# A change to a kernel

A Trainium2 kernel in raw Bass. Each change is traced through the code before it is run; then its result is given, and at the end why.

## The inputs

From the reference program:

~~~python
kernel_name = 'mk_gnn_preln_d1_gnn_r64_88fd55'
~~~

The reference program's inputs, by name, type and shape:

~~~text
x: float32 [50000, 256]
src: int32 [12500]
dst: int32 [12500]
L0_gnn_Wq: float32 [256, 256]
L0_gnn_Wk: float32 [256, 256]
L0_gnn_Wv: float32 [256, 256]
L0_gnn_Wo_w: float32 [256, 256]
L0_gnn_Wo_b: float32 [256]
L0_gnn_ln1_g: float32 [256]
L0_gnn_ln1_b: float32 [256]
L0_gnn_ln2_g: float32 [256]
L0_gnn_ln2_b: float32 [256]
L0_gnn_ffn_w1: float32 [256, 512]
L0_gnn_ffn_b1: float32 [512]
L0_gnn_ffn_w2: float32 [512, 256]
L0_gnn_ffn_b2: float32 [256]
~~~

## The kernel

This version passes the check below. Parts that the changes do not touch are left out, as marked.

~~~python
import numpy as np
import concourse.bass as bass
from concourse import mybir
from contextlib import ExitStack
N, E, D, H, F = 50000, 12500, 256, 8, 512
P = 128
KD = D // P
KF = F // P
HD = D // H
SCALE = HD ** -0.5
LN_EPS = 1e-5
SUM_EPS = 1e-8
GT = 4
GR = GT * P
EG = -(-E // GR)
EP = EG * GR
SC = P // H
SE = EP // SC
NG = -(-N // GR)
NFILL = 2 * EG
FR = -(-N // (P * NFILL))
NP = P * NFILL * FR
SKIP = 1 << 17
# ... lines 24 to 26 left out
ACT = mybir.ActivationFunctionType
ALU = mybir.AluOpType
AX = mybir.AxisListType
class Step:
    def __init__(self, c, i=None, unroll=1):
        self.c, self.i, self.unroll = c, i, unroll
    def __add__(self, d):
        return Step(self.c + d, self.i, self.unroll)
    def exists(self, n):
        return self.i is not None or 0 <= self.c < n
    def times(self, k, extra=0):
        return k * self.c + extra if self.i is None else self.i * (k * self.unroll) + (k * self.c + extra)
    def after(self, k):
        assert self.i is None or self.c >= k
        return self.c >= k
    def use(self, ring, k=1, extra=0):
        c = self.c // ring + 1
        return k * c + extra if self.i is None else self.i * (k * (self.unroll // ring)) + (k * c + extra)
# ... lines 45 to 52 left out
def hold(engine, semaphore, value, passed):
    engine.wait_ge(semaphore, value)
    engine.sem_inc(passed, 1)
def score_stage(nc, x, ends_cols, wq, wk, wv, wo_b, vt, score_dram, agg_dram):
    with ExitStack() as ctx:
        def sb(name, shape, dt=f32):
            return ctx.enter_context(nc.sbuf_tensor(name, shape, dt))
        def sem(name):
            return ctx.enter_context(nc.semaphore(name))
# ... lines 62 to 69 left out
        stats = sb("a_stats", [P, 2, 2, GT, 6])
        mv = sb("a_mv", [P, 2, 2, GT, 2])
        veps = sb("a_veps", [P, 2, 2, GT])
        rstd = sb("a_rstd", [P, 2, 2, GT])
        nmean = sb("a_nmean", [P, 2, 2, GT])
        nmr = sb("a_nmr", [P, 2, 2, GT])
# ... lines 76 to 83 left out
        T = ctx.enter_context(nc.psum_tensor("a_T", [P, KD, GR], f32))
        Q = ctx.enter_context(nc.psum_tensor("a_Q", [P, KD, GR], f32))
        K = ctx.enter_context(nc.psum_tensor("a_K", [P, KD, GR], f32))
        V0 = ctx.enter_context(nc.psum_tensor("a_V0", [P, GR], f32))
        S = ctx.enter_context(nc.psum_tensor("a_S", [P, GR], f32))
        V = [V0[:, :], K[:, 0, :]]
# ... lines 90 to 92 left out
        stats_done, mv_done, veps_done, rstd_done, nmr_done = (
            sem("a_stats_done"), sem("a_mv_done"), sem("a_veps_done"), sem("a_rstd_done"), sem("a_nmr_done"))
        h_done = [sem("a_hd_done"), sem("a_hs_done")]
        t_done = [sem("a_td_done"), sem("a_ts_done")]
        hi_done = [sem("a_hid_done"), sem("a_his_done")]
        lo_done = [sem("a_lod_done"), sem("a_los_done")]
# ... lines 99 to 102 left out
        passed, pool_passed = sem("a_passed"), sem("a_pool_passed")
        FIRST, LO, HI = -4, 2, 2 + (EG - 6) // 4 * 4
        with nc.Block() as block:
            @block.sync
            def _(sp):
                sp.dma_start(idx[:], ends_cols).then_inc(idx_in, 16)
                for raw, w in zip(w_raw, (wq, wk, wv)):
                    sp.dma_start(raw, w.rearrange("(k p) n -> p k n", p=P)).then_inc(w_in, 16)
                def step(s):
                    if s.exists(EG):
                        sp.wait_ge(s_out, s.times(1, 1))
                        sp.dma_start(score_dram[:, bass.ds(s.times(GR), GR)], score[s.c % 2][:])\
                          .then_inc(stored[s.c % 2], 16)
                pipeline(sp, 0, EG, LO, HI, 4, step)
                for r in range(2):
                    sp.wait_ge(stored[r], 16 * ((EG + 1 - r) // 2))
                sp.wait_ge(filled, 16 * NFILL)
            @block.gpsimd
            def _(pool):
# ... lines 122 to 133 left out
                def step(s):
                    g = s + 4
                    if g.exists(EG):
                        r = g.c % 4
                        for side in range(2):
                            if g.after(4):
                                pool.wait_ge(h_done[side], g.times(1, -3))
                        nc.gpsimd.tensor_copy(idx_now[g.c % 4][:], idx[:, bass.ds(g.times(2 * GT), 2 * GT)]).then_inc(idx_set, 1)
                        hold(pool, idx_set, g.times(1, 1), pool_passed)
                        for side in range(2):
                            for j in range(GT):
                                nc.gpsimd.indirect_dma_start(
                                    xg[side][r][:, j, :], None, x,
                                    bass.IndirectOffsetOnAxis(idx_now[g.c % 4][:, side * GT + j:side * GT + j + 1], 0),
                                ).then_inc(gathered[side][r], 16)
                    g = s + 2
                    if g.exists(EG):
                        r = g.c % 2
                        hold(pool, mv_done, g.times(1, 1), pool_passed)
                        nc.gpsimd.tensor_scalar(nmean[:, r], mv[:, r, :, :, 0], -1.0, 0.0, ALU.mult, ALU.add)
                        nc.gpsimd.tensor_scalar(veps[:, r], mv[:, r, :, :, 1], 1.0, LN_EPS, ALU.mult, ALU.add)\
                            .then_inc(veps_done, 1)
                        pool.wait_ge(veps_done, g.times(1, 1))
                        nc.gpsimd.tensor_tensor(rstd[:, r], veps[:, r], mhalf[:], ALU.pow).then_inc(rstd_done, 1)
                        pool.wait_ge(rstd_done, g.times(1, 1))
                        nc.gpsimd.tensor_tensor(nmr[:, r], nmean[:, r], rstd[:, r], ALU.mult)\
                            .then_inc(nmr_done, 1)
                pipeline(pool, FIRST, EG, LO, HI, 4, step)
            @block.vector
            def _(dve):
# ... lines 164 to 170 left out
                def step(s):
                    g = s + 2
                    if g.exists(EG):
                        r = g.c % 2
                        if g.after(2):
                            dve.wait_ge(nmr_done, g.times(1, -1))
                        for side in range(2):
                            dve.wait_ge(gathered[side][g.c % 4], g.use(4, 16 * GT))
                            for j in range(GT):
                                nc.vector.bn_stats(stats[:, r, side, j, :], xg[side][g.c % 4][:, j, :]).then_inc(stats_done, 1)
                        for side in range(2):
                            hold(dve, stats_done, g.times(2 * GT, (side + 1) * GT), passed)
                            for j in range(GT):
                                ins = nc.vector.bn_aggr(mv[:, r, side, j, :], stats[:, r, side, j, :])
                        ins.then_inc(mv_done, 1)
                    if s.exists(EG):
                        for c in range(KD):
                            dve.wait_ge(q_done, s.times(KD, c + 1))
                            dve.wait_ge(k_out, s.times(KD, c + 1))
                            if s.after(1):
                                dve.wait_ge(s_done, s.times(1))
                            nc.vector.tensor_tensor(prod[:, c, :], Q[:, c, :], ksb[:, c, :], ALU.mult)\
                                .then_inc(prod_done, 1)
                    g = s + 1
                    if g.exists(EG):
                        for side in range(2):
                            for c in range(KD):
                                dve.wait_ge(hi_done[side], g.times(KD, c + 1))
                                nc.vector.tensor_tensor(ht_lo[side][:, c, :], T[:, c, :],
                                                        ht_hi[side][:, c, :].bitcast(f32), ALU.subtract)\
                                    .then_inc(lo_done[side], 1)
                pipeline(dve, FIRST, EG, LO, HI, 4, step)
            @block.scalar
            def _(act):
                act.dma_start(bias_row[:], wo_b.broadcast_to([P, D])).then_inc(bias_in, 16)
                act.wait_ge(bias_in, 16)
                act.wait_ge(w_split, 3)
                table = agg_dram.rearrange("(n p r) d -> n p r d", n=NFILL, p=P)
                def step(s):
                    if s.exists(EG):
                        for n in range(NFILL // EG):
                            part = table[bass.ds(s.times(NFILL // EG, n), 1)].rearrange("o p r d -> (o p) r d")
                            act.dma_start(part, bias_row[:].rearrange("p (r d) -> p r d", r=1)
                                          .broadcast_to([P, FR, D])).then_inc(filled, 16)
                        for c in range(KD):
                            act.wait_ge(k_done, s.times(KD, c + 1))
                            if s.after(1):
                                act.wait_ge(prod_done, s.times(KD, c - 1))
                            nc.scalar.copy(ksb[:, c, :], K[:, c, :]).then_inc(k_out, 1)
                    g = s + 1
                    def high_part(side):
                        for c in range(KD):
                            act.wait_ge(t_done[side], g.times(1, 1))
                            nc.scalar.copy(ht_hi[side][:, c, :], T[:, c, :]).then_inc(hi_done[side], 1)
                    if g.exists(EG):
                        high_part(0)
                    if s.exists(EG):
                        for c in range(KD):
                            act.wait_ge(v_done, s.times(KD, c + 1))
                            nc.scalar.copy(vt[:, c, bass.ds(s.times(GR), GR)], V[c]).then_inc(v_out, 1)
                    if g.exists(EG):
                        high_part(1)
                    if s.exists(EG):
                        act.wait_ge(s_done, s.times(1, 1))
                        if s.after(2):
                            act.wait_ge(stored[s.c % 2], (s + -2).use(2, 16))
                        nc.scalar.mul(score[s.c % 2][:], S[0:H, :], SCALE).then_inc(s_out, 1)
                    g = s + 2
                    if g.exists(EG):
                        r = g.c % 2
                        act.wait_ge(nmr_done, g.times(1, 1))
                        act.wait_ge(rstd_done, g.times(1, 1))
                        for side in range(2):
                            if g.after(1):
                                act.wait_ge(t_done[side], g.times(1))
                            act.wait_ge(gathered[side][g.c % 4], g.use(4, 16 * GT))
                            for j in range(GT):
                                ins = nc.scalar.activation(h[side][:, j, :], xg[side][g.c % 4][:, j, :], ACT.Relu,
                                                           bias=nmr[:, r, side, j:j + 1], scale=rstd[:, r, side, j:j + 1])
                            ins.then_inc(h_done[side], 1)
                pipeline(act, FIRST, EG, LO, HI, 4, step)
            @block.tensor
            def _(pe):
# ... lines 254 to 261 left out
                def transpose(g, side):
                    pe.wait_ge(h_done[side], g.times(1, 1))
                    if side == 1:
                        pe.wait_ge(lo_done[0], g.times(KD, KD))
                    elif g.after(1):
                        pe.wait_ge(lo_done[1], g.times(KD))
                    for j in range(GT):
                        for k in range(KD):
                            ins = nc.tensor.transpose(T[:, k, j * P:(j + 1) * P],
                                                      h[side][:, j, k * P:(k + 1) * P], ident[:])
                    ins.then_inc(t_done[side], 1)
                def step(s):
                    g = s + 1
                    if s.exists(EG):
                        pe.wait_ge(lo_done[0], s.times(KD, KD))
                        if s.after(1):
                            pe.wait_ge(prod_done, s.times(KD))
                        for c in range(KD):
                            project(Q[:, c, :], 0, 0, c).then_inc(q_done, 1)
                        pe.wait_ge(lo_done[1], s.times(KD, KD))
                        if s.after(1):
                            pe.wait_ge(v_out, s.times(KD))
                        for c in range(KD):
                            project(K[:, c, :], 1, 1, c).then_inc(k_done, 1)
                    if g.exists(EG):
                        transpose(g, 0)
                    if s.exists(EG):
                        project(V[0], 2, 1, 0).then_inc(v_done, 1)
                        pe.wait_ge(k_out, s.times(KD, 1))
                        project(V[1], 2, 1, 1).then_inc(v_done, 1)
                    if g.exists(EG):
                        transpose(g, 1)
                    if s.exists(EG):
                        pe.wait_ge(prod_done, s.times(KD, KD))
                        if s.after(1):
                            pe.wait_ge(s_out, s.times(1))
                        for k in range(KD):
                            ins = nc.tensor.matmul(S[0:H, :], head_of[:, k, :], prod[:, k, :],
                                                   start=(k == 0), stop=(k == KD - 1))
                        ins.then_inc(s_done, 1)
                pipeline(pe, FIRST, EG, LO, HI, 4, step)
def softmax_stage(nc, dst_windows, score_dram, alpha_dram, cont_dram):
    with ExitStack() as ctx:
        def sb(name, shape, dt=f32):
            return ctx.enter_context(nc.sbuf_tensor(name, shape, dt))
        def sem(name):
            return ctx.enter_context(nc.semaphore(name))
# ... lines 309 to 318 left out
        row_ps = ctx.enter_context(nc.psum_tensor("b_row_ps", [P, 2, P], f32))
        col_ps = ctx.enter_context(nc.psum_tensor("b_col_ps", [P, 512], f32))
# ... lines 321 to 324 left out
        with nc.Block() as block:
            @block.gpsimd
            def _(pool):
                nc.gpsimd.memset(ident[:], 0.0).then_inc(consts, 1)
                nc.gpsimd.memset(one[:], 1.0).then_inc(consts, 1)
                pool.wait_ge(consts, 2)
                nc.gpsimd.affine_select(out=ident[:], in_=ident[:], compare_op=ALU.not_equal, fill=1.0, base=0,
                                        pattern=[[-1, P]], channel_multiplier=1).then_inc(consts, 1)
# ... lines 333 to 335 left out
                def done(ins):
                    n[0] += 1
                    ins.then_inc(dve_done, 1)
                    dve.wait_ge(dve_done, n[0])
# ... lines 340 to 370 left out
            @block.scalar
            def _(act):
                act.wait_ge(dve_done, marks["shifted"])
                nc.scalar.activation(weight[:], score[:], ACT.Exp).then_inc(exp_done, 1)
            @block.tensor
            def _(pe):
                pe.wait_ge(consts, 3)
                for number, (out, back) in enumerate(((fwd, 0), (run, 1), (fwd, 0), (run, 1))):
                    last = out[:, 0:1] if back else out[:, SE - 1:SE]
                    pe.wait_ge(dve_done, marks["scan", number])
                    nc.tensor.matmul(row_ps[0:1, 0, :], last, ident[:], start=True, stop=True)
                    nc.tensor.matmul(row_ps[0:1, 1, :], ends[:, back:back + 1], ident[:], start=True, stop=True)\
                        .then_inc(rows_done, 1)
                    pe.wait_ge(dve_done, marks["carry", number])
                    nc.tensor.matmul(col_ps[:, 0:1], carry[0:1, back:back + P], one[:], start=True, stop=True)\
                        .then_inc(col_done, 1)
            @block.sync
            def _(sp):
                sp.dma_start(score[:], score_dram.rearrange("h (c e) -> (h c) e", c=SC)).then_inc(loaded, 16)
                sp.dma_start(dst[:], dst_windows).then_inc(loaded, 16)
                sp.wait_ge(dve_done, marks["cont"])
                sp.dma_start(cont_dram.rearrange("o (c e) -> (o c) e", c=SC), cont[0:SC, 0:SE]).then_inc(stored, 16)
                sp.wait_ge(dve_done, marks["alpha"])
                sp.dma_start(alpha_dram.rearrange("h (c e) -> (h c) e", c=SC), weight[:]).then_inc(stored, 16)
                sp.wait_ge(stored, 32)
def message_stage(nc, dst_cols, next_cols, wo, wo_b, vt, alpha_dram, cont_dram, agg_dram):
    with ExitStack() as ctx:
        def sb(name, shape, dt=f32):
            return ctx.enter_context(nc.sbuf_tensor(name, shape, dt))
        def sem(name):
            return ctx.enter_context(nc.semaphore(name))
# ... lines 402 to 412 left out
        A = [ctx.enter_context(nc.psum_tensor(f"c_A{r}", [P, KD, GR], f32)) for r in range(2)]
        Y = [ctx.enter_context(nc.psum_tensor(f"c_Y{r}", [P, GT, D], f32)) for r in range(2)]
# ... lines 415 to 419 left out
        row_set, passed = sem("c_row_set"), sem("c_passed")
        FIRST, LO, HI = -1, 3, EG - 2
        with nc.Block() as block:
            @block.sync
            def _(sp):
                sp.dma_start(dst[:], dst_cols).then_inc(loaded, 16)
                sp.dma_start(nxt[:], next_cols).then_inc(loaded, 16)
                sp.dma_start(w[:], wo.rearrange("(k p) n -> p k n", p=P)).then_inc(loaded, 16)
                sp.dma_start(bias_row[:], wo_b.broadcast_to([P, D])).then_inc(loaded, 16)
                def step(s):
                    g = s + 1
                    if g.exists(EG):
                        r = g.c % 2
                        if g.after(2):
                            sp.wait_ge(total_done, g.times(KD, -KD))
                        sp.dma_start(alpha[r][:], alpha_dram[:, bass.ds(g.times(GR), GR)]).then_inc(group_in[r], 16)
                        sp.dma_start(cont[r][:], cont_dram[:, bass.ds(g.times(GR), GR)].broadcast_to([P, GR]))\
                          .then_inc(group_in[r], 16)
                pipeline(sp, FIRST, EG, LO, HI, 2, step)
            @block.tensor
            def _(pe):
                pe.wait_ge(consts, 3)
                pe.wait_ge(loaded, 64)
                def step(s):
                    g = s + 1
                    if g.exists(EG):
                        r = g.c % 2
                        pe.wait_ge(group_in[r], g.use(2, 32))
                        if g.after(2):
                            pe.wait_ge(msg_done, g.times(KD, -KD))
                        for c in range(KD):
                            nc.tensor.matmul(A[r][:, c, :], spread[:, c, :], alpha[r][:], start=True, stop=True)\
                                .then_inc(a_done, 1)
                    if s.exists(EG):
                        r = s.c % 2
                        pe.wait_ge(total_done, s.times(KD, KD))
                        if s.after(2):
                            pe.wait_ge(rows_done, s.times(1, -1))
                        for j in range(GT):
                            for k in range(KD):
                                ins = nc.tensor.matmul(Y[r][:, j, :], total[r][:, k, j * P:(j + 1) * P], w[:, k, :],
                                                       start=(k == 0), stop=(k == KD - 1))
                        ins.then_inc(y_done, 1)
                pipeline(pe, FIRST, EG, LO, HI, 2, step)
            @block.vector
            def _(dve):
                dve.wait_ge(loaded, 64)
                nc.vector.tensor_tensor(same[:], dst[:], nxt[:], ALU.is_equal).then_inc(same_done, 1)
                dve.wait_ge(same_done, 1)
                nc.vector.scalar_tensor_tensor(row_of[:], same[:], float(SKIP), dst[:], ALU.mult, ALU.add)\
                    .then_inc(index_done, 1)
                def step(s):
                    if s.exists(EG):
                        r = s.c % 2
                        dve.wait_ge(group_in[r], s.use(2, 32))
                        if s.after(2):
                            dve.wait_ge(y_done, s.times(1, -1))
                        for c in range(KD):
                            dve.wait_ge(a_done, s.times(KD, c + 1))
                            nc.vector.tensor_tensor(msg[r][:, c, :], A[r][:, c, :],
                                                    vt[:, c, bass.ds(s.times(GR), GR)], ALU.mult).then_inc(msg_done, 1)
                        for c in range(KD):
                            dve.wait_ge(msg_done, s.times(KD, c + 1))
                            if s.after(1):
                                dve.wait_ge(total_done, s.times(KD, c - 1))
                            before = total[1 - r][:, c, GR - 1:GR] if s.after(1) else 0.0
                            nc.vector.tensor_tensor_scan(total[r][:, c, :], cont[r][:], msg[r][:, c, :], before,
                                                         ALU.mult, ALU.add).then_inc(total_done, 1)
                    g = s + -1
                    if g.exists(EG):
                        r = g.c % 2
                        dve.wait_ge(y_done, g.times(1, 1))
                        if g.after(2):
                            dve.wait_ge(scattered[r], (g + -2).use(2, 16 * GT))
                        nc.vector.tensor_tensor(rows[r][:], Y[r][:], bias_row[:].rearrange("p (j d) -> p j d", j=1)
                                                .broadcast_to([P, GT, D]), ALU.add).then_inc(rows_done, 1)
                pipeline(dve, 0, EG + 1, LO, HI, 2, step)
            @block.gpsimd
            def _(pool):
                nc.gpsimd.memset(spread[:], 1.0).then_inc(consts, 1)
                pool.wait_ge(consts, 1)
                nc.gpsimd.affine_select(out=spread[:], in_=spread[:], compare_op=ALU.is_ge, fill=0.0, base=0,
                                        pattern=[[P, KD], [1, P]], channel_multiplier=-HD).then_inc(consts, 1)
                pool.wait_ge(consts, 2)
                nc.gpsimd.affine_select(out=spread[:], in_=spread[:], compare_op=ALU.is_ge, fill=0.0, base=HD - 1,
                                        pattern=[[-P, KD], [-1, P]], channel_multiplier=HD).then_inc(consts, 1)
                pool.wait_ge(index_done, 1)
                def step(s):
                    if s.exists(EG):
                        r = s.c % 2
                        pool.wait_ge(rows_done, s.times(1, 1))
                        nc.gpsimd.tensor_copy(row_now[r][:], row_of[:, bass.ds(s.times(GT), GT)]).then_inc(row_set, 1)
                        hold(pool, row_set, s.times(1, 1), passed)
                        for j in range(GT):
                            nc.gpsimd.indirect_dma_start(
                                agg_dram, bass.IndirectOffsetOnAxis(row_now[r][:, j:j + 1], 0),
                                rows[r][:, j, :], None, bounds_check=N - 1, oob_is_err=False,
                            ).then_inc(scattered[r], 16)
                pipeline(pool, 0, EG, LO, HI, 2, step)
                for r in range(2):
                    pool.wait_ge(scattered[r], 16 * GT * ((EG + 1 - r) // 2))
def node_stage(nc, x, given, w1, w2, out, agg_dram):
    with ExitStack() as ctx:
        def sb(name, shape, dt=f32):
            return ctx.enter_context(nc.sbuf_tensor(name, shape, dt))
        def sem(name):
            return ctx.enter_context(nc.semaphore(name))
        def psum(name, shape):
            return ctx.enter_context(nc.psum_tensor(name, shape, f32))
        XR, ZR = 8, 4
        w1_raw, w2_raw = sb("d_w1_raw", [P, KD, F]), sb("d_w2_raw", [P, KF, D])
        w1_hi, w1_lo = sb("d_w1_hi", [P, KD, F], f32r), sb("d_w1_lo", [P, KD, F], f32r)
        w2_hi, w2_lo = sb("d_w2_hi", [P, KF, D], f32r), sb("d_w2_lo", [P, KF, D], f32r)
        g1_col, b1_col, fb1_col = sb("d_g1_col", [P, KD]), sb("d_b1_col", [P, KD]), sb("d_fb1_col", [P, KF])
# ... lines 534 to 538 left out
        z = [sb(f"d_z{r}", [P, GT, D]) for r in range(ZR)]
        zn = [sb(f"d_zn{r}", [P, GT, D]) for r in range(2)]
        zt_hi, zt_lo = sb("d_zt_hi", [P, KD, GR], f32r), sb("d_zt_lo", [P, KD, GR], f32r)
        act_full = sb("d_act", [P, KF, GR])
        act_hi, act_lo = sb("d_act_hi", [P, KF, GR], f32r), sb("d_act_lo", [P, KF, GR], f32r)
        ut = sb("d_ut", [P, KD, GR])
        o = [sb(f"d_o{r}", [P, GT, D]) for r in range(2)]
        norm = {n: dict(stats=sb(f"d_stats_{n}", [P, 2, GT, 6]), mv=sb(f"d_mv_{n}", [P, 2, GT, 2]),
                        veps=sb(f"d_veps_{n}", [P, 2, GT]), rstd=sb(f"d_rstd_{n}", [P, 2, GT]),
                        nmean=sb(f"d_nmean_{n}", [P, 2, GT]), nmr=sb(f"d_nmr_{n}", [P, 2, GT]), stats_done=sem(f"d_stats_done_{n}"),
                        mv_done=sem(f"d_mv_done_{n}"), veps_done=sem(f"d_veps_done_{n}"),
                        rstd_done=sem(f"d_rstd_done_{n}"), nmr_done=sem(f"d_nmr_done_{n}")) for n in "xzy"}
        T, FF = psum("d_T", [P, KD, GR]), psum("d_F", [P, 2, GR])
        Y = [psum(f"d_Y{r}", [P, GT, D]) for r in range(2)]
        w_in, consts, prep, bias_ps = sem("d_w_in"), sem("d_consts"), sem("d_prep"), sem("d_bias_ps")
        x_in = [sem(f"d_x_in{r}") for r in range(XR)]
        b2_in = [sem(f"d_b2_in{r}") for r in range(XR)]
# ... lines 556 to 558 left out
        t_done, hi_done, lo_done = sem("d_t_done"), sem("d_hi_done"), sem("d_lo_done")
        f_done, gelu_done, ghi_done, glo_done = sem("d_f_done"), sem("d_gelu_done"), sem("d_ghi_done"), sem("d_glo_done")
        ut_done = sem("d_ut_done")
        ffn_done, centred, o_done = sem("d_ffn_done"), sem("d_centred"), sem("d_o_done")
        passed, pool_passed = sem("d_passed"), sem("d_pool_passed")
# ... lines 564 to 566 left out
                   (b2_wide, v["b2"].rearrange("o (j d) -> o j d", j=1).broadcast_to([P, GT, D])),
                   (res_col, v["fb2_col"]))
        N_IN = 16 * (2 + len(vectors))
        FIRST, LO, HI, LAST = -5, 4, NG - 6, NG + 1
        PREP = 8
        def rows_of(table, g):
            at = g.times(GR) if g.i is not None or g.c < NG - 1 else N - GR
            return table[bass.ds(at, GR), :].rearrange("(p j) d -> p j d", j=GT)
        with nc.Block() as block:
            @block.sync
            def _(sp):
                sp.dma_start(w1_raw[:], w1.rearrange("(k p) n -> p k n", p=P)).then_inc(w_in, 16)
                sp.dma_start(w2_raw[:], w2.rearrange("(k p) n -> p k n", p=P)).then_inc(w_in, 16)
                for to, of in vectors:
                    sp.dma_start(to[:], of).then_inc(w_in, 16)
                def step(s):
                    g = s + 5
                    if g.exists(NG):
                        if g.after(XR):
                            sp.wait_ge(o_done, g.times(1, 1 - XR))
                        sp.dma_start(xt[g.c % XR][:], rows_of(x, g)).then_inc(x_in[g.c % XR], 16)
                    g = s + -1
                    if g.exists(NG):
                        sp.wait_ge(o_done, g.times(1, 1))
                        if g.i is None and g.c == NG - 1:
                            sp.wait_ge(stored[(g.c - 1) % 2], (g + -1).use(2, 16))
                        sp.dma_start(rows_of(out, g), o[g.c % 2][:]).then_inc(stored[g.c % 2], 16)
                pipeline(sp, FIRST, LAST, LO, HI, 8, step)
                for r in range(2):
                    sp.wait_ge(stored[r], 16 * ((NG + 1 - r) // 2))
            @block.gpsimd
            def _(pool):
                nc.gpsimd.memset(ident[:], 0.0).then_inc(consts, 1)
                nc.gpsimd.memset(mhalf[:], -0.5).then_inc(consts, 1)
                pool.wait_ge(consts, 2)
                nc.gpsimd.affine_select(out=ident[:], in_=ident[:], compare_op=ALU.not_equal, fill=1.0, base=0,
                                        pattern=[[-1, P]], channel_multiplier=1).then_inc(consts, 1)
                pool.wait_ge(w_in, N_IN)
                def scales(n, g):
                    q, r = norm[n], g.c % 2
                    hold(pool, q["mv_done"], g.times(1, 1), pool_passed)
                    if n != "y":
                        nc.gpsimd.tensor_scalar(q["nmean"][:, r], q["mv"][:, r, :, 0], -1.0, 0.0, ALU.mult, ALU.add)
                    nc.gpsimd.tensor_scalar(q["veps"][:, r], q["mv"][:, r, :, 1], 1.0, LN_EPS, ALU.mult, ALU.add)\
                        .then_inc(q["veps_done"], 1)
                    pool.wait_ge(q["veps_done"], g.times(1, 1))
                    nc.gpsimd.tensor_tensor(q["rstd"][:, r], q["veps"][:, r], mhalf[:], ALU.pow)\
                        .then_inc(q["rstd_done"], 1)
                    if n != "y":
                        pool.wait_ge(q["rstd_done"], g.times(1, 1))
                        nc.gpsimd.tensor_tensor(q["nmr"][:, r], q["nmean"][:, r], q["rstd"][:, r], ALU.mult)\
                            .then_inc(q["nmr_done"], 1)
                def step(s):
                    g = s + 2
                    if g.exists(NG):
                        pool.wait_ge(h_done, g.times(1, 1))
                        pool.dma_start(z[g.c % ZR][:], rows_of(agg_dram, g), accum_op=ALU.add)\
                            .then_inc(agg_in[g.c % ZR], 16)
                        pool.dma_start(xt[g.c % XR][:], b2_wide[:], accum_op=ALU.add).then_inc(b2_in[g.c % XR], 16)
                    g = s + 3
                    if g.exists(NG):
                        scales("x", g)
                    g = s + -1
                    if g.exists(NG):
                        scales("y", g)
                    g = s + 2
                    if g.exists(NG):
                        scales("z", g)
                pipeline(pool, FIRST, LAST, LO, HI, 8, step)
            @block.vector
            def _(dve):
                n = [0]
                def done(ins):
                    n[0] += 1
                    ins.then_inc(prep, 1)
                    dve.wait_ge(prep, n[0])
# ... lines 643 to 650 left out
                done(nc.vector.tensor_tensor(w2_lo[:], w2_raw[:], w2_hi[:].bitcast(f32), ALU.subtract))
                done(nc.vector.tensor_tensor(res_col[:], res_col[:], b1_col[:], ALU.add))
                def statistics(name, g, t):
                    q, r = norm[name], g.c % 2
                    for j in range(GT):
                        nc.vector.bn_stats(q["stats"][:, r, j, :], t[:, j, :]).then_inc(q["stats_done"], 1)
                    hold(dve, q["stats_done"], g.times(GT, GT), passed)
                    for j in range(GT):
                        ins = nc.vector.bn_aggr(q["mv"][:, r, j, :], q["stats"][:, r, j, :])
                    ins.then_inc(q["mv_done"], 1)
                def low_part(s, c):
                    dve.wait_ge(ghi_done, s.times(KF, c + 1))
                    nc.vector.tensor_tensor(act_lo[:, c, :], act_full[:, c, :], act_hi[:, c, :].bitcast(f32),
                                            ALU.subtract).then_inc(glo_done, 1)
                def step(s):
                    y = s + -1
                    q, yr = norm["y"], y.c % 2
                    if y.exists(NG):
                        dve.wait_ge(ffn_done, y.times(1, 1))
                        statistics("y", y, Y[yr])
                        hold(dve, q["mv_done"], y.times(1, 1), passed)
                        for j in range(GT):
                            nc.vector.scalar_tensor_tensor(Y[yr][:, j, :], Y[yr][:, j, :], q["mv"][:, yr, j, 0:1],
                                                           g2_row[:], ALU.subtract, ALU.mult).then_inc(centred, 1)
                    if s.exists(NG):
                        low_part(s, 0)
                    g = s + 2
                    if g.exists(NG):
                        dve.wait_ge(agg_in[g.c % ZR], g.use(ZR, 16))
                        statistics("z", g, z[g.c % ZR])
                    if s.exists(NG):
                        low_part(s, 1)
                        low_part(s, 2)
                    if y.exists(NG):
                        hold(dve, q["rstd_done"], y.times(1, 1), passed)
                        hold(dve, b2_in[y.c % XR], y.use(XR, 16), passed)
                        hold(dve, centred, y.times(GT, GT), passed)
                        if y.after(2):
                            dve.wait_ge(stored[yr], (y + -2).use(2, 16))
                        for j in range(GT):
                            ins = nc.vector.scalar_tensor_tensor(o[yr][:, j, :], Y[yr][:, j, :], q["rstd"][:, yr, j:j + 1],
                                                                 xt[y.c % XR][:, j, :], ALU.mult, ALU.add)
                        ins.then_inc(o_done, 1)
                    if s.exists(NG):
                        low_part(s, 3)
                    g = s + 1
                    if g.exists(NG):
                        dve.wait_ge(hi_done, g.times(1, 1))
                        nc.vector.tensor_tensor(zt_lo[:], T[:], zt_hi[:].bitcast(f32), ALU.subtract).then_inc(lo_done, 1)
                    g = s + 4
                    if g.exists(NG):
                        dve.wait_ge(x_in[g.c % XR], g.use(XR, 16))
                        statistics("x", g, xt[g.c % XR])
                pipeline(dve, FIRST, LAST, LO, HI, 8, step)
            @block.scalar
            def _(act):
                act.wait_ge(prep, PREP)
                def normalize(name, g, to, of, j, func=ACT.Identity):
                    q, r = norm[name], g.c % 2
                    return nc.scalar.activation(to[:, j, :], of[:, j, :], func, bias=q["nmr"][:, r, j:j + 1],
                                                scale=q["rstd"][:, r, j:j + 1])
                def step(s):
                    def norm_z(tiles):
                        g = s + 1
                        if g.exists(NG):
                            if 0 in tiles:
                                act.wait_ge(norm["z"]["nmr_done"], g.times(1, 1))
                                if g.after(2):
                                    act.wait_ge(t_done, g.times(1, -1))
                            for j in tiles:
                                ins = normalize("z", g, zn[g.c % 2], z[g.c % ZR], j)
                            if GT - 1 in tiles:
                                ins.then_inc(zn_done, 1)
                    def norm_x(tiles):
                        g = s + 3
                        if g.exists(NG):
                            if 0 in tiles:
                                act.wait_ge(norm["x"]["nmr_done"], g.times(1, 1))
                            for j in tiles:
                                ins = normalize("x", g, z[g.c % ZR], xt[g.c % XR], j, ACT.Relu)
                            if GT - 1 in tiles:
                                ins.then_inc(h_done, 1)
                    def gelu(c):
                        if s.exists(NG):
                            act.wait_ge(f_done, s.times(KF, c + 1))
                            if s.after(1):
                                act.wait_ge(glo_done, s.times(KF, c + 1 - KF))
                            nc.scalar.activation(act_full[:, c, :], FF[:, c % 2, :], ACT.Gelu, bias=fb1_col[:, c:c + 1])\
                                .then_inc(gelu_done, 1)
                    def high_part(c):
                        if s.exists(NG):
                            act.wait_ge(gelu_done, s.times(KF, c + 1))
                            nc.scalar.activation(act_hi[:, c, :], act_full[:, c, :], ACT.Identity).then_inc(ghi_done, 1)
                    norm_z((0, 1))
                    gelu(0)
                    norm_z((2,))
                    high_part(0)
                    gelu(1)
                    norm_z((3,))
                    high_part(1)
                    gelu(2)
                    norm_x((0,))
                    high_part(2)
                    gelu(3)
                    norm_x((1,))
                    high_part(3)
                    g = s + 1
                    if g.exists(NG):
                        act.wait_ge(t_done, g.times(1, 1))
                        nc.scalar.activation(zt_hi[:], T[:], ACT.Identity).then_inc(hi_done, 1)
                    norm_x((2, 3))
                    if g.exists(NG):
                        act.wait_ge(lo_done, g.times(1, 1))
                        for k in range(KD):
                            nc.scalar.activation(ut[:, k, :], T[:, k, :], ACT.Identity, bias=res_col[:, k:k + 1],
                                                 scale=g1_col[:, k:k + 1]).then_inc(ut_done, 1)
                pipeline(act, FIRST, LAST, LO, HI, 8, step)
            @block.tensor
            def _(pe):
# ... lines 770 to 777 left out
                def step(s):
                    out = Y[s.c % 2]
                    if s.exists(NG):
                        pe.wait_ge(lo_done, s.times(1, 1))
                        for c in range(KF):
                            if s.after(1) or c >= 2:
                                pe.wait_ge(gelu_done, s.times(KF, c - 1))
                            for k in range(KD):
                                for p, (w, a) in enumerate(((w1_hi, zt_hi), (w1_hi, zt_lo), (w1_lo, zt_hi))):
                                    ins = nc.tensor.matmul(FF[:, c % 2, :], w[:, k, c * P:(c + 1) * P], a[:, k, :],
                                                           start=(k == 0 and p == 0), stop=(k == KD - 1 and p == 2))
                            ins.then_inc(f_done, 1)
                        if s.after(2):
                            pe.wait_ge(o_done, s.times(1, -1))
                        pe.wait_ge(ut_done, s.times(KD, KD))
                        for j in range(GT):
                            for k in range(KD):
                                nc.tensor.matmul(out[:, j, k * P:(k + 1) * P], ut[:, k, j * P:(j + 1) * P], ident[:],
                                                 is_transpose=True, start=(j % 2 == 0 and k == 0), stop=False,
                                                 skip_group_check=True)
                    g = s + 1
                    if g.exists(NG):
                        pe.wait_ge(zn_done, g.times(1, 1))
                        if g.after(1):
                            pe.wait_ge(lo_done, g.times(1))
                            pe.wait_ge(ut_done, g.times(KD))
                        for j in range(GT):
                            for k in range(KD):
                                ins = nc.tensor.transpose(T[:, k, j * P:(j + 1) * P],
                                                          zn[g.c % 2][:, j, k * P:(k + 1) * P], ident[:])
                        ins.then_inc(t_done, 1)
                    if s.exists(NG):
                        for c in range(KF):
                            pe.wait_ge(glo_done, s.times(KF, c + 1))
                            for j in range(GT):
                                for a, w in ((act_hi, w2_hi), (act_lo, w2_hi), (act_hi, w2_lo)):
                                    ins = nc.tensor.matmul(out[:, j, :], a[:, c, j * P:(j + 1) * P], w[:, c, :],
                                                           start=False, stop=(c == KF - 1 and w is w2_lo),
                                                           skip_group_check=True)
                        ins.then_inc(ffn_done, 1)
                pipeline(pe, FIRST, LAST, LO, HI, 8, step)
def program(nc, x, ends_cols, dst_row_cols, next_cols, dst_windows, wq, wk, wv, wo, wo_b, g2, b2,
            g1_col, b1_col, fb1_col, fb2_col, w1, w2, out):
    with ExitStack() as ctx:
        score_dram = nc.dram_tensor("score_scratch", [H, EP], f32).ap()
        alpha_dram = nc.dram_tensor("alpha_scratch", [H, EP], f32).ap()
        cont_dram = nc.dram_tensor("cont_scratch", [1, EP], f32).ap()
        agg_dram = nc.dram_tensor("agg_scratch", [NP, D], f32).ap()
        with nc.sbuf_tensor("vt", [P, KD, EP], f32) as vt:
# ... lines 827 to 831 left out
def kernel(**inputs):
# ... lines 833 to 846 left out
    L = "L0_gnn_"
# ... lines 848 to 857 left out
        fb1_col=_np.ascontiguousarray(given[L + "ffn_b1"].reshape(KF, P).T),
# ... lines 859 to 861 left out
    for name, a in arrays.items():
        a = _np.ascontiguousarray(a)
        host[f"in_{name}"] = a
        args[name] = nc.dram_tensor(f"in_{name}", a.shape, _mybir.dt.from_np(a.dtype), kind="ExternalInput").ap()
    args["out"] = nc.dram_tensor("out_0", (N, D), _mybir.dt.float32, kind="ExternalOutput").ap()
# ... lines 867 to 870 left out
~~~

## The check

Each version is built for the chip and then run in the instruction-level simulator with its race detector on. The run must end, and the outputs must be finite and agree with the reference within bounds. A version can fail by a data race, a semaphore race, a deadlock, NaN or inf, wrong values, a read of memory that it has not written, or a refusal by the build. The simulator fills memory that was never written with NaN and refuses most reads of bytes that still belong to an earlier tile.

## Change 1, to the kernel above

~~~diff
--- before.py
+++ after.py
@@ -526,7 +526,7 @@
             return ctx.enter_context(nc.semaphore(name))
         def psum(name, shape):
             return ctx.enter_context(nc.psum_tensor(name, shape, f32))
-        XR, ZR = 8, 4
+        XR, ZR, NR = 8, 4, 4
         w1_raw, w2_raw = sb("d_w1_raw", [P, KD, F]), sb("d_w2_raw", [P, KF, D])
         w1_hi, w1_lo = sb("d_w1_hi", [P, KD, F], f32r), sb("d_w1_lo", [P, KD, F], f32r)
         w2_hi, w2_lo = sb("d_w2_hi", [P, KF, D], f32r), sb("d_w2_lo", [P, KF, D], f32r)
@@ -539,16 +539,16 @@
         z = [sb(f"d_z{r}", [P, GT, D]) for r in range(ZR)]
         zn = [sb(f"d_zn{r}", [P, GT, D]) for r in range(2)]
         zt_hi, zt_lo = sb("d_zt_hi", [P, KD, GR], f32r), sb("d_zt_lo", [P, KD, GR], f32r)
-        act_full = sb("d_act", [P, KF, GR])
         act_hi, act_lo = sb("d_act_hi", [P, KF, GR], f32r), sb("d_act_lo", [P, KF, GR], f32r)
         ut = sb("d_ut", [P, KD, GR])
         o = [sb(f"d_o{r}", [P, GT, D]) for r in range(2)]
-        norm = {n: dict(stats=sb(f"d_stats_{n}", [P, 2, GT, 6]), mv=sb(f"d_mv_{n}", [P, 2, GT, 2]),
-                        veps=sb(f"d_veps_{n}", [P, 2, GT]), rstd=sb(f"d_rstd_{n}", [P, 2, GT]),
-                        nmean=sb(f"d_nmean_{n}", [P, 2, GT]), nmr=sb(f"d_nmr_{n}", [P, 2, GT]), stats_done=sem(f"d_stats_done_{n}"),
+        norm = {n: dict(stats=sb(f"d_stats_{n}", [P, NR, GT, 6]), mv=sb(f"d_mv_{n}", [P, NR, GT, 2]),
+                        veps=sb(f"d_veps_{n}", [P, NR, GT]), rstd=sb(f"d_rstd_{n}", [P, NR, GT]),
+                        nmean=sb(f"d_nmean_{n}", [P, NR, GT]), nmr=sb(f"d_nmr_{n}", [P, NR, GT]), stats_done=sem(f"d_stats_done_{n}"),
                         mv_done=sem(f"d_mv_done_{n}"), veps_done=sem(f"d_veps_done_{n}"),
                         rstd_done=sem(f"d_rstd_done_{n}"), nmr_done=sem(f"d_nmr_done_{n}")) for n in "xzy"}
-        T, FF = psum("d_T", [P, KD, GR]), psum("d_F", [P, 2, GR])
+        FF = psum("d_F", [P, KF, GR])
+        T = FF[:, 0:KD, :]
         Y = [psum(f"d_Y{r}", [P, GT, D]) for r in range(2)]
         w_in, consts, prep, bias_ps = sem("d_w_in"), sem("d_consts"), sem("d_prep"), sem("d_bias_ps")
         x_in = [sem(f"d_x_in{r}") for r in range(XR)]
@@ -567,7 +567,7 @@
                    (b2_wide, v["b2"].rearrange("o (j d) -> o j d", j=1).broadcast_to([P, GT, D])),
                    (res_col, v["fb2_col"]))
         N_IN = 16 * (2 + len(vectors))
-        FIRST, LO, HI, LAST = -5, 4, NG - 6, NG + 1
+        FIRST, LO, HI, LAST = -6, 3, NG - 7, NG + 1
         PREP = 8
         def rows_of(table, g):
             at = g.times(GR) if g.i is not None or g.c < NG - 1 else N - GR
@@ -580,7 +580,7 @@
                 for to, of in vectors:
                     sp.dma_start(to[:], of).then_inc(w_in, 16)
                 def step(s):
-                    g = s + 5
+                    g = s + 6
                     if g.exists(NG):
                         if g.after(XR):
                             sp.wait_ge(o_done, g.times(1, 1 - XR))
@@ -603,7 +603,7 @@
                                         pattern=[[-1, P]], channel_multiplier=1).then_inc(consts, 1)
                 pool.wait_ge(w_in, N_IN)
                 def scales(n, g):
-                    q, r = norm[n], g.c % 2
+                    q, r = norm[n], g.c % NR
                     hold(pool, q["mv_done"], g.times(1, 1), pool_passed)
                     if n != "y":
                         nc.gpsimd.tensor_scalar(q["nmean"][:, r], q["mv"][:, r, :, 0], -1.0, 0.0, ALU.mult, ALU.add)
@@ -617,13 +617,13 @@
                         nc.gpsimd.tensor_tensor(q["nmr"][:, r], q["nmean"][:, r], q["rstd"][:, r], ALU.mult)\
                             .then_inc(q["nmr_done"], 1)
                 def step(s):
-                    g = s + 2
+                    g = s + 3
                     if g.exists(NG):
                         pool.wait_ge(h_done, g.times(1, 1))
                         pool.dma_start(z[g.c % ZR][:], rows_of(agg_dram, g), accum_op=ALU.add)\
                             .then_inc(agg_in[g.c % ZR], 16)
                         pool.dma_start(xt[g.c % XR][:], b2_wide[:], accum_op=ALU.add).then_inc(b2_in[g.c % XR], 16)
-                    g = s + 3
+                    g = s + 4
                     if g.exists(NG):
                         scales("x", g)
                     g = s + -1
@@ -651,7 +651,7 @@
                 done(nc.vector.tensor_tensor(w2_lo[:], w2_raw[:], w2_hi[:].bitcast(f32), ALU.subtract))
                 done(nc.vector.tensor_tensor(res_col[:], res_col[:], b1_col[:], ALU.add))
                 def statistics(name, g, t):
-                    q, r = norm[name], g.c % 2
+                    q, r = norm[name], g.c % NR
                     for j in range(GT):
                         nc.vector.bn_stats(q["stats"][:, r, j, :], t[:, j, :]).then_inc(q["stats_done"], 1)
                     hold(dve, q["stats_done"], g.times(GT, GT), passed)
@@ -660,17 +660,17 @@
                     ins.then_inc(q["mv_done"], 1)
                 def low_part(s, c):
                     dve.wait_ge(ghi_done, s.times(KF, c + 1))
-                    nc.vector.tensor_tensor(act_lo[:, c, :], act_full[:, c, :], act_hi[:, c, :].bitcast(f32),
+                    nc.vector.tensor_tensor(act_lo[:, c, :], FF[:, c, :], act_hi[:, c, :].bitcast(f32),
                                             ALU.subtract).then_inc(glo_done, 1)
                 def step(s):
                     y = s + -1
-                    q, yr = norm["y"], y.c % 2
+                    q, yr, yn = norm["y"], y.c % 2, y.c % NR
                     if y.exists(NG):
                         dve.wait_ge(ffn_done, y.times(1, 1))
                         statistics("y", y, Y[yr])
-                        hold(dve, q["mv_done"], y.times(1, 1), passed)
+                        dve.wait_ge(q["mv_done"], y.times(1, 1))
                         for j in range(GT):
-                            nc.vector.scalar_tensor_tensor(Y[yr][:, j, :], Y[yr][:, j, :], q["mv"][:, yr, j, 0:1],
+                            nc.vector.scalar_tensor_tensor(Y[yr][:, j, :], Y[yr][:, j, :], q["mv"][:, yn, j, 0:1],
                                                            g2_row[:], ALU.subtract, ALU.mult).then_inc(centred, 1)
                     if s.exists(NG):
                         low_part(s, 0)
@@ -682,13 +682,13 @@
                         low_part(s, 1)
                         low_part(s, 2)
                     if y.exists(NG):
-                        hold(dve, q["rstd_done"], y.times(1, 1), passed)
-                        hold(dve, b2_in[y.c % XR], y.use(XR, 16), passed)
-                        hold(dve, centred, y.times(GT, GT), passed)
+                        dve.wait_ge(q["rstd_done"], y.times(1, 1))
+                        dve.wait_ge(b2_in[y.c % XR], y.use(XR, 16))
+                        dve.wait_ge(centred, y.times(GT, GT))
                         if y.after(2):
                             dve.wait_ge(stored[yr], (y + -2).use(2, 16))
                         for j in range(GT):
-                            ins = nc.vector.scalar_tensor_tensor(o[yr][:, j, :], Y[yr][:, j, :], q["rstd"][:, yr, j:j + 1],
+                            ins = nc.vector.scalar_tensor_tensor(o[yr][:, j, :], Y[yr][:, j, :], q["rstd"][:, yn, j:j + 1],
                                                                  xt[y.c % XR][:, j, :], ALU.mult, ALU.add)
                         ins.then_inc(o_done, 1)
                     if s.exists(NG):
@@ -696,8 +696,8 @@
                     g = s + 1
                     if g.exists(NG):
                         dve.wait_ge(hi_done, g.times(1, 1))
-                        nc.vector.tensor_tensor(zt_lo[:], T[:], zt_hi[:].bitcast(f32), ALU.subtract).then_inc(lo_done, 1)
-                    g = s + 4
+                        nc.vector.tensor_tensor(zt_lo[:], T, zt_hi[:].bitcast(f32), ALU.subtract).then_inc(lo_done, 1)
+                    g = s + 5
                     if g.exists(NG):
                         dve.wait_ge(x_in[g.c % XR], g.use(XR, 16))
                         statistics("x", g, xt[g.c % XR])
@@ -706,7 +706,7 @@
             def _(act):
                 act.wait_ge(prep, PREP)
                 def normalize(name, g, to, of, j, func=ACT.Identity):
-                    q, r = norm[name], g.c % 2
+                    q, r = norm[name], g.c % NR
                     return nc.scalar.activation(to[:, j, :], of[:, j, :], func, bias=q["nmr"][:, r, j:j + 1],
                                                 scale=q["rstd"][:, r, j:j + 1])
                 def step(s):
@@ -722,7 +722,7 @@
                             if GT - 1 in tiles:
                                 ins.then_inc(zn_done, 1)
                     def norm_x(tiles):
-                        g = s + 3
+                        g = s + 4
                         if g.exists(NG):
                             if 0 in tiles:
                                 act.wait_ge(norm["x"]["nmr_done"], g.times(1, 1))
@@ -733,14 +733,12 @@
                     def gelu(c):
                         if s.exists(NG):
                             act.wait_ge(f_done, s.times(KF, c + 1))
-                            if s.after(1):
-                                act.wait_ge(glo_done, s.times(KF, c + 1 - KF))
-                            nc.scalar.activation(act_full[:, c, :], FF[:, c % 2, :], ACT.Gelu, bias=fb1_col[:, c:c + 1])\
+                            nc.scalar.activation(FF[:, c, :], FF[:, c, :], ACT.Gelu, bias=fb1_col[:, c:c + 1])\
                                 .then_inc(gelu_done, 1)
                     def high_part(c):
                         if s.exists(NG):
                             act.wait_ge(gelu_done, s.times(KF, c + 1))
-                            nc.scalar.activation(act_hi[:, c, :], act_full[:, c, :], ACT.Identity).then_inc(ghi_done, 1)
+                            nc.scalar.activation(act_hi[:, c, :], FF[:, c, :], ACT.Identity).then_inc(ghi_done, 1)
                     norm_z((0, 1))
                     gelu(0)
                     norm_z((2,))
@@ -757,7 +755,7 @@
                     g = s + 1
                     if g.exists(NG):
                         act.wait_ge(t_done, g.times(1, 1))
-                        nc.scalar.activation(zt_hi[:], T[:], ACT.Identity).then_inc(hi_done, 1)
+                        nc.scalar.activation(zt_hi[:], T, ACT.Identity).then_inc(hi_done, 1)
                     norm_x((2, 3))
                     if g.exists(NG):
                         act.wait_ge(lo_done, g.times(1, 1))
@@ -780,11 +778,13 @@
                     if s.exists(NG):
                         pe.wait_ge(lo_done, s.times(1, 1))
                         for c in range(KF):
-                            if s.after(1) or c >= 2:
-                                pe.wait_ge(gelu_done, s.times(KF, c - 1))
+                            if c < KD:
+                                pe.wait_ge(ut_done, s.times(KD, c + 1))
+                            elif s.after(1):
+                                pe.wait_ge(glo_done, s.times(KF, c + 1 - KF))
                             for k in range(KD):
                                 for p, (w, a) in enumerate(((w1_hi, zt_hi), (w1_hi, zt_lo), (w1_lo, zt_hi))):
-                                    ins = nc.tensor.matmul(FF[:, c % 2, :], w[:, k, c * P:(c + 1) * P], a[:, k, :],
+                                    ins = nc.tensor.matmul(FF[:, c, :], w[:, k, c * P:(c + 1) * P], a[:, k, :],
                                                            start=(k == 0 and p == 0), stop=(k == KD - 1 and p == 2))
                             ins.then_inc(f_done, 1)
                         if s.after(2):
@@ -799,8 +799,7 @@
                     if g.exists(NG):
                         pe.wait_ge(zn_done, g.times(1, 1))
                         if g.after(1):
-                            pe.wait_ge(lo_done, g.times(1))
-                            pe.wait_ge(ut_done, g.times(KD))
+                            pe.wait_ge(glo_done, g.times(KF, KD - KF))
                         for j in range(GT):
                             for k in range(KD):
                                 ins = nc.tensor.transpose(T[:, k, j * P:(j + 1) * P],
~~~

### Trace

1. Hunks in order.
 - `XR, ZR, NR = 8, 4, 4` adds a ring depth.
 - `act_full` (SBUF, 8 KiB per partition) goes. The small `norm` tiles grow from 2 to 4 slots. `FF` becomes [P, 4, 512] and `T` is `FF[:, 0:KD, :]`.
 - `FIRST, LO, HI` become -6, 3, NG-7.
 - SP loads x for s+6 (was s+5). Pool does the `z`/`xt` accumulating DMAs for s+3 (was s+2) and `scales("x")` for s+4 (was s+3).
 - DVE: `% NR` slots; `low_part` reads `FF`; four `hold`s become plain waits; x statistics for s+5 (was s+4).
 - ACT: `norm_x` for s+4; gelu writes in place in `FF`, its `glo_done` wait removed; `high_part` reads `FF`.
 - PE: the `gelu_done` wait becomes `ut_done` for c<2 and `glo_done` for c>=2; the next transpose waits `glo_done` instead of `lo_done` and `ut_done`.

2. Space and legality. `FF` takes 4 banks (512 fp32 is one bank). Each `Y` is 4*256*4 = 4096 bytes, 2 banks, so the total is 8 of 8. SBUF shrinks: the stats growth is 192 bytes per name and the others are smaller, against 8 KiB freed. ACT reads and writes fp32 PSUM, which is allowed. In `low_part`, DVE has one PSUM input (`FF`) and one SBUF input (`act_hi`); the Trainium skill's "PSUM" page forbids only two PSUM tensor inputs. In `zt_lo` the same holds. Each matmul and transpose output stays in one bank.

3. Loop bounds. NG = 98, HI = 91, LO = 3, giving 88 steps, 11 trips of 8. Rings 8, 4 and 2 divide 8. `after` asserts c >= k inside the loop. The smallest c is 3: y = 2 against `y.after(2)` holds; SP's g = 9 against 8 holds; `s.after(2)` holds. The largest loop s is 90, so g = 96 < 98, and the special last group 97 falls at s = 91, outside. At s = -6 SP loads group 0; DVE x statistics start at s = -5, Pool x at -4. The loop helper `pipeline` is left out; only its arguments are checked here.

4. Does the bank sharing race at banks 0 and 1? Group s: matmul c writes bank c, then `f_done`, gelu in place, `gelu_done`, `high_part` reads, `ghi_done`, `low_part` reads, `glo_done`. The transpose of s+1 writes banks 0 and 1 after `glo_done >= g.times(4, -2)`, which is 4s+2. For s = 0 that is 2, so low parts 0 and 1 of group 0; for s = 50 it is 202. ACT's reads precede through `ghi_done`. Closed.

5. Next the T users. `t_done`, ACT reads T into `zt_hi`, `hi_done`, DVE reads T, `lo_done`, ACT reads T[k] for `ut`, `ut_done`. At PE step s, matmul c = 0 waits `ut_done >= 2s+1`: ut k = 0 is done, and the ACT access still open is bank 1, another bank. c = 1 waits 2s+2. DVE's read closed with `lo_done`, waited just above. So no collision of PE with ACT or DVE. The dropped `lo_done`/`ut_done` waits in the transpose are covered: PE already waited both for group s earlier in the step.

6. Banks 2 and 3: at s>=1, c = 2 waits `glo_done >= 4s-1` and c = 3 waits 4s. These are low parts 2 and 3 of group s-1, their last readers. At s = 0 there is no wait; any preparation work in the left-out PE lines precedes, because `zn_done` comes from ACT, which starts after `prep >= 8`, and `lo_done >= 1` follows that. What those lines write is not known.

7. Could removing ACT's `glo_done` wait expose `act_hi`? `high_part(c)` at s+1 overwrites a tile that DVE `low_part(s, c)` and the PE second product of s read. ACT waits `f_done` of s+1; PE issued that matmul after the second product of s, which waited all four `glo_done` of s, and the "TensorE" page says MATMULs complete in program order. So both readers are finished. `act_lo` follows the same way through `ghi_done`. `ut` for s+1 is written after `t_done(s+1)`, behind the PE transposes that read ut(s).

8. Accumulation bits: every `FF` group starts with `start=` true at k = 0, p = 0 and owns its bank until its stop. Gelu's write in PSUM changes no bit, and no later matmul accumulates over it: bank c is next opened by a transpose or by a starting matmul. Values are unharmed.

9. `z` ring, depth 4. ACT step s writes z for s+4, slot s%4. The last reader of that slot, `norm_z(s)`, ran at ACT step s-1. DVE statistics of z(s) precede it through `mv_done`, Pool, `nmr_done`. Its accumulating DMA was awaited on `agg_in` there. Is the new position too close? At s = 0: h(4) goes to slot 0, z(0) was normalised at s = -1. It fits exactly. The DMA into slot g%4 waits `h_done(g)`, so its `agg_in` increment follows DVE's wait for g-4.

10. `xt` ring, depth 8. Live groups are s-1 to s+6, eight. SP for g = s+6 waits `o_done >= s-1`, so group s-2, the slot's previous owner, is written out. At g = 8 that is 1. That output waited `b2_in`, so the DMA into the slot had landed, and `x_in` is reused after its wait. `b2_in` for g at Pool step g-3 follows Pool's `mv_done` y(g-5), after DVE's wait for g-8.

11. Small rings, 4 slots. x `mv` of g+4 is written at DVE step g-1, after `agg_in(g+1)`, which implies `h_done(g+1)` and so Pool's read of g. x `nmr` of g+4 is written at Pool step g after `h_done(g+3)`. z statistics of g+4 come after `ffn_done(g+1)`; Pool's z values for g+4 come after y(g+1). For y, DVE's reads of `yn` match Pool's slot `g.c % NR`.

12. The `hold` removals. Each keeps its wait: `mv_done`, `rstd_done`, `b2_in`, `centred`. The dropped part is an increment of `passed`, and no printed wait names `passed`. The same-engine read of `mv` as a pointer scalar, which the "VectorE" page says needs a semaphore, still has one. Values of y are complete at y+1.

13. Deadlock, step s. PE: `ut_done(s)` and `glo_done(s-1)` come from step s-1. ACT: `nmr` z(s+1) from Pool s-1; gelu needs only `f_done`. DVE low parts 0 and 1 need `agg_in(s+2)` from Pool s-1, `h_done(s+2)` from ACT s-2. PE's transpose then needs `glo_done` 4s+2 and `zn_done`, neither of which needs t(s+1). ACT's `norm_x(s+4)` needs Pool step s: `h_done(s+3)` from ACT s-1, `mv_done` x(s+4) from DVE s-1. Pool y(s-1) needs DVE's early part of s; DVE's finish waits `rstd_done` from it. SP's load needs o of s-2, from DVE s-1. Every edge points to an earlier place; no cycle.

14. Weighing. No fault is found. The riskiest access is the transpose of s+1 into the banks where group s's gelu values lie, closed by `pe.wait_ge(glo_done, g.times(KF, KD - KF))`, with `pe.wait_ge(ut_done, s.times(KD, c + 1))` closing the return. Remaining doubt lies in the left-out preparation lines that may touch `T` or `FF`. The forecast is a pass.

Verdict before the run: it passes the check (chance of passing: 86 in 100).

### Result

The version passed the check.

## Why change 1 passed

A near version failed with a data race:

~~~text
RaceCondition: Single-core race (core 0)
WRITE(d_mv_x) without proper synchronization with prior op READ(d_mv_x) which is Pool instruction #471, but this WRITE is only synchronized with Pool instructions through #467.
Prior Instruction I-3603 :  PL TensorScalarPtr out=[dt.float32@d_nmean_x_set:[[8, 128], [1, 4]]] in=[dt.float32@d_mv_x_set:[[16, 128], [2, 4]], -1, 0] op0=AluOpType.mult reverse0=False op1=AluOpType.add reverse1=False apply_transpose=False is_tensor_scalar_addr=False is_scalar_tensor_tensor=False is_tensor_tensor_scan=False negate_second_output=False 
[cut]
~~~

From that version to this one (the hunks that bear on the fault; 3 others are left out):

~~~diff
--- before.py
+++ after.py
@@ -527,5 +527,5 @@
         def psum(name, shape):
             return ctx.enter_context(nc.psum_tensor(name, shape, f32))
-        XR, ZR = 8, 4
+        XR, ZR, NR = 8, 4, 4
         w1_raw, w2_raw = sb("d_w1_raw", [P, KD, F]), sb("d_w2_raw", [P, KF, D])
         w1_hi, w1_lo = sb("d_w1_hi", [P, KD, F], f32r), sb("d_w1_lo", [P, KD, F], f32r)
@@ -543,7 +543,7 @@
         ut = sb("d_ut", [P, KD, GR])
         o = [sb(f"d_o{r}", [P, GT, D]) for r in range(2)]
-        norm = {n: dict(stats=sb(f"d_stats_{n}", [P, 2, GT, 6]), mv=sb(f"d_mv_{n}", [P, 2, GT, 2]),
-                        veps=sb(f"d_veps_{n}", [P, 2, GT]), rstd=sb(f"d_rstd_{n}", [P, 2, GT]),
-                        nmean=sb(f"d_nmean_{n}", [P, 2, GT]), nmr=sb(f"d_nmr_{n}", [P, 2, GT]), stats_done=sem(f"d_stats_done_{n}"),
+        norm = {n: dict(stats=sb(f"d_stats_{n}", [P, NR, GT, 6]), mv=sb(f"d_mv_{n}", [P, NR, GT, 2]),
+                        veps=sb(f"d_veps_{n}", [P, NR, GT]), rstd=sb(f"d_rstd_{n}", [P, NR, GT]),
+                        nmean=sb(f"d_nmean_{n}", [P, NR, GT]), nmr=sb(f"d_nmr_{n}", [P, NR, GT]), stats_done=sem(f"d_stats_done_{n}"),
                         mv_done=sem(f"d_mv_done_{n}"), veps_done=sem(f"d_veps_done_{n}"),
                         rstd_done=sem(f"d_rstd_done_{n}"), nmr_done=sem(f"d_nmr_done_{n}")) for n in "xzy"}
@@ -604,5 +604,5 @@
                 pool.wait_ge(w_in, N_IN)
                 def scales(n, g):
-                    q, r = norm[n], g.c % 2
+                    q, r = norm[n], g.c % NR
                     hold(pool, q["mv_done"], g.times(1, 1), pool_passed)
                     if n != "y":
@@ -652,5 +652,5 @@
                 done(nc.vector.tensor_tensor(res_col[:], res_col[:], b1_col[:], ALU.add))
                 def statistics(name, g, t):
-                    q, r = norm[name], g.c % 2
+                    q, r = norm[name], g.c % NR
                     for j in range(GT):
                         nc.vector.bn_stats(q["stats"][:, r, j, :], t[:, j, :]).then_inc(q["stats_done"], 1)
@@ -707,5 +707,5 @@
                 act.wait_ge(prep, PREP)
                 def normalize(name, g, to, of, j, func=ACT.Identity):
-                    q, r = norm[name], g.c % 2
+                    q, r = norm[name], g.c % NR
                     return nc.scalar.activation(to[:, j, :], of[:, j, :], func, bias=q["nmr"][:, r, j:j + 1],
                                                 scale=q["rstd"][:, r, j:j + 1])
@@ -779,9 +779,8 @@
                         pe.wait_ge(lo_done, s.times(1, 1))
                         for c in range(KF):
-                            if s.after(1):
-                                if c < KD:
-                                    pe.wait_ge(ut_done, s.times(KD, c + 1))
-                                else:
-                                    pe.wait_ge(glo_done, s.times(KF, c + 1 - KF))
+                            if c < KD:
+                                pe.wait_ge(ut_done, s.times(KD, c + 1))
+                            elif s.after(1):
+                                pe.wait_ge(glo_done, s.times(KF, c + 1 - KF))
                             for k in range(KD):
                                 for p, (w, a) in enumerate(((w1_hi, zt_hi), (w1_hi, zt_lo), (w1_lo, zt_hi))):
~~~

The change moves DVE's x statistics to `g = s + 5` and Pool's `scales("x", g)` to s+4, while DVE's z wait stays at s+2.

With two slots, the statistics of x(g+2) overwrite `mv` slot g%2 at DVE step g-3. The `agg_in` wait there is for g-1, and Pool issues that DMA at step g-4 before its read of x(g), so this wait does not cover the read. From g = 2 on, another wait does: `hi_done` of g-2, which ACT gives only after its `nmr_done` wait for x(g+1); from g = 4 on, DVE's wait for `rstd_done` of y(g-4) does too. The first two groups have neither: at DVE step -2, x(3) is written to slot 1 behind `agg_in` of group 0 alone, and at DVE step -3, x(2) is written to slot 0 with no z group in existence. The message fits: Pool's `TensorScalarPtr` reads `d_mv_x` with row pitch 16, two slots, and the DVE write is ordered only through #467. The pair is likely x(0) read, x(2) write.

With `NR` = 4, slot g%4 is rewritten for x(g+4) at DVE step g-1. That follows `dve.wait_ge(agg_in[g.c % ZR], g.use(ZR, 16))` for g+1, whose DMA waited `h_done`, and so Pool's read of x(g). In the original, x(g+2) came at DVE step g-2, after `agg_in` of g.

A second near fault, not run to a message: group 0's first matmuls skipped `ut_done` under `s.after(1)`, while ACT may still read T. `if c < KD:` now waits always.

The rule, from the code and the message: each slot rewrite needs a semaphore chain from its last reader, where that reader is on another engine.

The trace in hindsight. The forecast was right. Step 11 decided it: `agg_in(g+1)` before the x `mv` write of g+4 is the true chain, recounted at DVE step g-1. It did not dwell on the start-up groups, but the chain holds there too: x(4) is written at DVE step -1, after `agg_in` of group 1. Step 5 closed the `ut_done` risk, group 0 included (counts 1 and 2).

Step 13 is false in "DVE low parts 0 and 1 need `agg_in(s+2)`": `low_part(s, 0)` stands before that wait; only part 1 onward follows it. The no-cycle finding stands.

Steps 3, 6 and 14 rested on the left-out `pipeline` and PE preparation lines. The pass settles for the checker that they do not break this version; it settles nothing about the chip.

To carry over. When a producer and its consumer are moved a step earlier while the wait that ordered slot reuse stays put, recount the ring depth against that wait, and repeat the count for the first groups, where guards such as `exists` and `after` drop waits.
